# A change to a kernel

A Trainium2 kernel in raw Bass. Each change is traced through the code before it is run; then its result is given, and at the end why.

## The inputs

From the reference program:

~~~python
kernel_name = 'mk_flamingo_gated_d2_seqx_r4_4772d9'
~~~

The reference program's inputs, by name, type and shape:

~~~text
x: float32 [2, 1024, 256]
ctx_1024: float32 [2, 64, 256]
g_xattn: float32 [2]
g_ffn: float32 [2]
L0_xattn_Wq: float32 [256, 256]
L0_xattn_bq: float32 [256]
L0_xattn_Wk: float32 [256, 256]
L0_xattn_bk: float32 [256]
L0_xattn_Wv: float32 [256, 256]
L0_xattn_bv: float32 [256]
L0_ffn_gate_w: float32 [256, 16]
L0_ffn_w1: float32 [16, 256, 128]
L0_ffn_w3: float32 [16, 256, 128]
L0_ffn_w2: float32 [16, 128, 256]
L1_xattn_W: float32 [256, 512]
L1_xattn_b: float32 [256]
L1_ffn_w1_w: float32 [1024, 256]
L1_ffn_w1_s: float32 [1024]
L1_ffn_w2_w: float32 [1024, 256]
L1_ffn_w2_s: float32 [1024]
L1_ffn_h1_w: float32 [1024, 1024]
L1_ffn_h1_s: float32 [1024]
L1_ffn_h2_w: float32 [1024, 1024]
L1_ffn_h2_s: float32 [1024]
L1_ffn_w3_w: float32 [256, 1024]
L1_ffn_w3_s: float32 [256]
~~~

## The kernel

This version passes the check below. Parts that the changes do not touch are left out, as marked.

~~~python
from contextlib import ExitStack
import concourse.bass as bass
from concourse import mybir
F32 = mybir.dt.float32
F32R = mybir.dt.float32r
I32 = mybir.dt.int32
U32 = mybir.dt.uint32
F16 = mybir.dt.float16
BF16 = mybir.dt.bfloat16
ALU = mybir.AluOpType
ACT = mybir.ActivationFunctionType
AX = mybir.AxisListType
P = 128
D = 256
DK = D // P
T = 2048
NT = T // P
TG = 4
GN = TG * P
NG = NT // TG
NB = 2
KEYS = 64
E = 16
H = 128
TOPK = 2
# ... lines 26 to 28 left out
NPAN = FK + 2 * 2 * FK + DK * FK * P // PANEL
EXP_COLS = DK * 2 * H + D
EPS = 1e-5
NBLK = T * TOPK // P + E - 1
# ... lines 33 to 39 stand in the diff
R_BV, R_B1, R_S3, R_G, R_N = 0, 256, 512, 768, 772
DE = D + E
SC = KEYS + E
K_TRI, K_R = 0, P
K_B = K_R + P
K_E = K_B + NBLK
K_TOK = K_E + E
K_SEG = K_TOK + NT
K_N = K_SEG + E * NT
class Chain:
    def __init__(self, eng, sem):
        self.eng, self.sem, self.n = eng, sem, 0
    def __call__(self, ins):
        self.n += 1
        ins.then_inc(self.sem, 1)
    def done(self):
        self.eng.wait_ge(self.sem, self.n)
    def restart(self):
        self.done()
        self.eng.sem_clear(self.sem)
        self.n = 0
def flamingo_kernel(nc, x, ctxT, cols, rows, wq, wkT, wvT, gate, experts, w1T, w2T, panels, consts, identity, out):
    with ExitStack() as ctx:
# ... lines 63 to 73 left out
        def sem(name):
            return ctx.enter_context(nc.semaphore(name))
# ... lines 76 to 83 left out
        X, _ = place("X", [P, NT, D])
# ... lines 85 to 97 left out
        ident, _ = place("ident", [P, P])
        colv, _ = place("colv", [P, C_N])
        tg, _ = place("tg", [P, 4])
        w3s, _ = place("w3s", [P, D])
# ... lines 102 to 109 left out
        ones, _ = place("ones", [1, P])
# ... lines 111 to 113 left out
        perm, _ = place("perm", [P, NBLK], U32)
        eoff, _ = place("eoff", [1, NBLK + 1], I32)
# ... lines 116 to 121 left out
            def put(name, shape, dt=F32):
                size = 2 if dt in (F16, BF16) else 4
                for n in shape[1:]:
                    size *= n
                offset = top[0]
                top[0] += size + -size % 32
                assert top[0] <= end, (name, top[0], end)
                return nc.alloc_sbuf_tensor_at(name, shape, dt, offset=offset)
            return put
        e_off = w_end - 4 * LATE * PANEL
        put = over(e_off, b_end)
        EH, EL = put("EH", [P, E * EXP_COLS], F32R), put("EL", [P, E * EXP_COLS], F32R)
        put = over(w_off, e_off)
# ... lines 135 to 138 left out
        rowv = put("rowv", [1, R_N])
# ... lines 140 to 146 left out
        ones128 = put("ones128", [P, P])
        xT = put("xT", [P, 2, DK, GN])
        xb = put("xb", [P, 2, TG, D])
        NES = 6
        ES = put("ES", [P, NES, EXP_COLS])
        krep = put("krep", [P, P, TOPK * TG], F16)
        put = over(xt_off, sg_off)
        ohr = put("ohr", [P, NG, P, TOPK * TG], F16)
        put = over(sg_off, xn_off)
        bsg, bh = put("bsg", [P, 2, H]), put("bh", [P, 2, H])
        nm1 = put("nm1", [P, D])
        ld, ex, wden = (put(n, [P, NT]) for n in ("ld", "ex", "wden"))
        pblk, pslot = put("pblk", [P, TOPK, NT]), put("pslot", [P, TOPK, NT])
        rnk, pos16 = put("rnk", [P, NG, TOPK, TG]), put("pos16", [P, NG, TOPK, TG], F16)
        first = put("first", [P, TOPK, TG], BF16)
        kbrep, tok16 = put("kbrep", [P, NBLK, NT], F16), put("tok16", [P, NT], F16)
        put = over(sg_off, sg_off + 8 * 2 * H)
        pr = put("pr", [P, 2, TG, KEYS])
        put = over(wlo_off - 4 * 2 * PANEL, wlo_off)
        W1s = put("W1s", [P, DK, D])
        cmean = put("cmean", [P, DK * NB, P])
        put = over(xn_off, wlo_off - 4 * 2 * PANEL)
        pT = put("pT", [KEYS, GN])
        nmx, den = put("nmx", [P, TG]), put("den", [P, TG])
        eq, both = put("eq", [P, TOPK, NT, E], F16), put("both", [P, NT, E], F16)
        m8 = put("m8", [P, NT, 8])
        ix8 = put("ix8", [P, NT, 8], U32)
        ixf = put("ixf", [P, TOPK, NT])
        ohb = put("ohb", [P, TOPK, NBLK, NT], F16)
        kc = nc.alloc_sbuf_tensor_at("kc", [P, K_N], F32, offset=wlo_off)
        put = over(wlo_off + 4 * (K_N + -K_N % 8), wlo_off + 4 * 2 * PANEL)
        tri16, ones16 = (put(n, [P, P], F16) for n in ("tri16", "ones16"))
        pb16, pblk16 = put("pb16", [P, E], F16), put("pblk16", [P, TOPK, NT], F16)
        onesE = put("onesE", [P, E])
        mv1, mv2 = put("mv1", [P, TG, 2]), put("mv2", [P, TG, 2])
        veps1, veps2, mean2 = (put(n, [P, NT]) for n in ("veps1", "veps2", "mean2"))
        put = over(r_off, route_end)
# ... lines 184 to 191 stand in the diff
        bxh, bxl = put("bxh", [P, 2, DK, P], F32R), put("bxl", [P, 2, DK, P], F32R)
        bhh, bhl = put("bhh", [P, 2, H], F32R), put("bhl", [P, 2, H], F32R)
        outb = nc.alloc_sbuf_tensor_at("outb", [P, TG, D], F32, offset=bl_off)
        hA = [Ah[:, :].rearrange("p (k t) -> p k t", k=FK), Al[:, :].rearrange("p (k t) -> p k t", k=FK)]
        hB = [Bh[:, :].rearrange("p (k t) -> p k t", k=FK), Bl[:, :].rearrange("p (k t) -> p k t", k=FK)]
        bank = [psum(f"bank{i}") for i in range(8)]
        dma_x = [sem(f"dma_x{b}") for b in range(2)]
        dma_key, dma_q, dma_id, dma_v, dma_c, dma_w = (sem(n) for n in ("dma_key", "dma_q", "dma_id", "dma_v", "dma_c", "dma_w"))
        dma_pan = [sem(f"dma_pan{b}") for b in range(4)]
        dma_exp = [sem(f"dma_exp{b}") for b in range(NES)]
        dma_xb, dma_ys = [sem(f"dma_xb{b}") for b in range(2)], [sem(f"dma_ys{b}") for b in range(4)]
        dma_xg = [sem(f"dma_xg{b}") for b in range(4)]
        dma_yg = [sem(f"dma_yg{j}") for j in range(TG)]
        pool_own, dve_own = sem("pool_own"), sem("dve_own")
        pool_flag = sem("pool_flag")
        act_eh, pool_el, dve_el = sem("act_eh"), sem("pool_el"), sem("dve_el")
# ... lines 208 to 213 stand in the diff
        pe_xT, act_xT, dve_rk = sem("pe_xT"), sem("act_xT"), sem("dve_rk")
        dve_flag, act_pan, dve_pan = sem("dve_flag"), sem("act_pan"), sem("dve_pan")
        pool_late, dve_chk = sem("pool_late"), sem("dve_chk")
        dma_chk, dma_gen = [sem(f"dma_chk{b}") for b in range(2)], [sem(f"dma_gen{b}") for b in range(2)]
        ln_var, ln_rstd = ([sem(f"{n}{i}") for i in range(LN)] for n in ("ln_var", "ln_rstd"))
        pool_fac, act_xb, dve_x1 = sem("pool_fac"), sem("act_xb"), sem("dve_x1")
        pe_s, dve_s, act_p, dve_pn, pe_pT, act_pT, pe_lg, pe_o = (sem(n) for n in (
# ... lines 221 to 227 stand in the diff
                                        ("f_pe", "f_act", "f_h", "f_hh", "f_hl"))
        f_w3, f_w3r = [sem("f_w3a"), sem("f_w3b")], sem("f_w3r")
        f_out, f_dma = sem("f_out"), sem("f_dma")
        n_x2, n_T, n_h3, n_l3, n_row, n_p1, n_xn, n_T4, n_h4, n_l4 = (sem(n) for n in (
            "n_x2", "n_T", "n_h3", "n_l3", "n_row", "n_p1", "n_xn", "n_T4", "n_h4", "n_l4"))
        lo_ready, lo_used = sem("lo_ready"), sem("lo_used")
# ... lines 234 to 236 left out
        xb_dram = nc.dram_tensor("xb_dram", (T, D), F32, kind="Internal").ap()
        ys_dram = nc.dram_tensor("ys_dram", (NBLK * P, D), F32, kind="Internal").ap()
        def load_raw(eng, n):
            if n >= 4:
# ... lines 241 to 246 stand in the diff
        def panel(w):
            return Wr[:, w * PANEL:(w + 1) * PANEL], Wraw[:, w * PANEL:(w + 1) * PANEL]
        def tiles(g):
            return lambda j: X[:, (g % NG) * TG + j, :]
        def group(g):
            return X[:, (g % NG) * TG:(g % NG) * TG + TG, :]
        @block.sync
        def _(eng):
# ... lines 255 to 258 left out
            def rows_of(g):
                if g >= 2:
                    eng.wait_ge(dma_x[g % 2], 16 * (g // 2))
                eng.dma_start(X[:, g * TG:(g + 1) * TG, :], x_tiles[:, g * TG:(g + 1) * TG, :]).then_inc(dma_x[g % 2], 16)
# ... lines 263 to 274 left out
            eng.dma_start(kc[:, :], consts).then_inc(dma_c, 16)
            for g in range(2, NG):
                rows_of(g)
            for e in range(4, NES):
# ... lines 279 to 290 stand in the diff
            eng.wait_ge(pool_el, POOL_EL)
# ... lines 292 to 298 stand in the diff
                    eng.dma_start(ys_blocks(i - 2), yb[:, (i - 2) % 4, :]).then_inc(dma_ys[(i - 2) % 4], 16)
                if i >= 4 and i % 2 == 0 and i // 2 - 2 < NRAW:
                    load_raw(eng, i // 2 - 2)
            eng.wait_ge(b_y, NBLK)
            for j in range(TG):
                eng.wait_ge(dma_yg[j], 16 * TOPK)
# ... lines 305 to 333 left out
        def _(eng):
# ... lines 335 to 337 left out
            def factor1(g):
                ts = slice(g * TG, (g + 1) * TG)
                eng.wait_ge(ln_var[0], g + 1)
                eng.tensor_tensor(rstd1[:, ts], veps1[:, ts], mhalf[:, :], ALU.pow).then_inc(ln_rstd[0], 1)
            def factors2(g):
                ts = slice(g * TG, (g + 1) * TG)
                eng.wait_ge(ln_var[1], g + 1)
                eng.tensor_tensor(rstd2[:, ts], veps2[:, ts], mhalf[:, :], ALU.pow).then_inc(ln_rstd[1], 1)
# ... lines 346 to 351 stand in the diff
            def root(which, g):
                eng.wait_ge(ln_var[which], g + 1)
# ... lines 354 to 383 stand in the diff
                eng.indirect_dma_start(out=xg[:, i % 4, :], out_offset=None, in_=xb_dram,
                                       in_offset=bass.IndirectOffsetOnAxis(ap=perm[:, i:i + 1], axis=0)
                                       ).then_inc(dma_xg[i % 4], 16)
            def gather_rows(g):
# ... lines 388 to 395 left out
            def add_row(g):
                eng.wait_ge(n_T, g + 1)
                b = g // (NG // NB)
                eng.tensor_tensor(group(g), group(g), crow[:, b:b + 1, :].to_broadcast([P, TG, D]),
                                  ALU.add).then_inc(n_row, 1)
            def add_residual(g):
                eng.wait_ge(f_w3r, 2 * g + 3)
                eng.tensor_tensor(outb[:, :, :], outb[:, :, :], group(g), ALU.add).then_inc(f_out, 1)
            for b in range(4):
                eng.wait_ge(dma_ys[b], 16 * len(range(b, NBLK, 4)))
# ... lines 406 to 436 left out
        def statistics(eng, own, src, which, g, make=None):
# ... lines 438 to 443 left out
            for j in range(TG):
                make_next(j + 1)
                if make:
                    eng.wait_ge(own.sem, made[j])
# ... lines 448 to 454 left out
            eng.tensor_scalar(veps[:, which, :], mv[:, which, :, 1], EPS, None, ALU.add).then_inc(ln_var[which], 1)
        @block.vector
        def _(eng):
            own = Chain(eng, dve_own)
            def statistics1(g):
                eng.wait_ge(dma_x[g % 2], 16 * (g // 2) + 16)
                for j in range(TG):
                    own(eng.bn_stats(stats[:, j, :], tiles(g)(j)))
                own.done()
                for j in range(TG):
                    own(eng.bn_aggr(mv1[:, j, :], stats[:, j, :]))
                own.done()
                eng.tensor_scalar(veps1[:, g * TG:(g + 1) * TG], mv1[:, :, 1], EPS, None, ALU.add).then_inc(ln_var[0], 1)
            def rows_added(g):
                for q in range(2):
                    half = slice(g * TG + 2 * q, g * TG + 2 * q + 2)
                    eng.wait_ge(pe_o, 2 * g + q + 1)
                    eng.tensor_tensor(X[:, half, :], bank[4 + 2 * (g % 2) + q][:, :].rearrange("p (t d) -> p t d", t=2),
                                      X[:, half, :], ALU.add).then_inc(dve_x1, 1)
            def statistics2(g):
                ts = slice(g * TG, (g + 1) * TG)
                for j in range(TG):
                    eng.wait_ge(dve_x1, 2 * g + j // 2 + 1)
# ... lines 478 to 484 left out
                eng.tensor_scalar(veps2[:, ts], mv2[:, :, 1], EPS, None, ALU.add).then_inc(ln_var[1], 1)
            def logits_of(g):
                return bank[g % 2][:, 0:TG * SC].rearrange("p (t n) -> p t n", t=TG)
            def scores_shifted(g):
# ... lines 489 to 498 left out
                eng.reduce_max(nmx[:, :], pr[:, g % 2, :, :], AX.X, negate=True).then_inc(dve_s, 1)
            def weights_normalised(g):
                eng.wait_ge(act_p, TG * (g + 1))
                own(eng.reciprocal(den[:, :], den[:, :]))
                own.done()
                eng.tensor_tensor(pr[:, g % 2, :, :], pr[:, g % 2, :, :], den[:, :].unsqueeze(2).to_broadcast([P, TG, KEYS]),
                                  ALU.mult).then_inc(dve_pn, 1)
            c_e = kc[:, K_E:K_E + E]
            def two_largest(g):
# ... lines 508 to 521 left out
                eng.tensor_tensor(both[:, ts, :], eq[:, 0, ts, :], eq[:, 1, ts, :], ALU.add).then_inc(dve_both, 1)
            def rank_picked(g):
                ts = slice(g * TG, (g + 1) * TG)
                eng.wait_ge(pe_rank, g + 1)
                eng.tensor_tensor(rtmp[:, :, :, :], eq[:, :, ts, :],
                                  bank[g % 2][:, TG * SC:TG * (SC + E)].rearrange("p (t e) -> p t e", t=TG).unsqueeze(1)
                                  .to_broadcast([P, TOPK, TG, E]), ALU.mult).then_inc(dve_rk, 1)
            def row_hot(g):
# ... lines 530 to 536 left out
                if g == 0:
                    eng.wait_ge(act_rep, 1)
                eng.tensor_tensor(ohr[:, g, :, :], krep[:, :, :],
                                  pos16[:, g, :, :].rearrange("p r t -> p (r t)").unsqueeze(1).to_broadcast([P, P, TOPK * TG]),
                                  ALU.is_equal).then_inc(dve_ohr, 1)
            own(eng.memset(ones[:, :], 1.0))
            own(eng.memset(flagf[:, :], 0.0))
            own.done()
            eng.memset(ones128[:, :], 1.0).then_inc(dve_setup, 1)
            eng.wait_ge(dma_q, 16 * 2)
            own(eng.reduce_sum(wqs[:, :], Wq[:, :, :], AX.X))
            own.done()
            own(eng.tensor_scalar(wqs[:, :], wqs[:, :], 1.0 / D, None, ALU.mult))
            own.done()
            eng.tensor_tensor(Wq[:, :, :], Wq[:, :, :], wqs[:, :].unsqueeze(2).to_broadcast([P, DK, D]),
                              ALU.subtract).then_inc(dve_setup, 1)
            eng.wait_ge(pe_setup, PE_GM)
            for b in range(NB):
                ins = eng.scalar_tensor_tensor(QKx[:, :, b, KEYS:SC], bank[2][:, 0:E].unsqueeze(1).to_broadcast([P, DK, E]),
                                               -1.0 / D, gw[:, :, :], ALU.mult, ALU.add)
                if b < NB - 1:
                    own(ins)
            own.done()
            ins.then_inc(dve_setup, 1)
            statistics1(0)
# ... lines 562 to 579 stand in the diff
                two_largest(g)
                if g + 1 < NG:
                    weights_normalised(g + 1)
                rows_added(g)
                statistics2(g)
# ... lines 585 to 591 stand in the diff
            own(eng.tensor_tensor_scan(pinc[:, :], onesE[:, :], padf[:, :], 0.0, ALU.mult, ALU.add))
            own.done()
            own(eng.tensor_tensor(pb16[:, :], pinc[:, :], padf[:, :], ALU.subtract))
            own.done()
            own(eng.tensor_tensor(sbm[:, :, :, :].rearrange("p r t e -> p (r t) e"), eq[:, :, :, :].rearrange("p r t e -> p (r t) e"),
                                  pb16[:, :].unsqueeze(1).to_broadcast([P, TOPK * NT, E]), ALU.mult))
            own.done()
            own(eng.reduce_sum(pblk[:, :, :], sbm[:, :, :, :], AX.X))
            own.done()
            own(eng.tensor_tensor(pslot[:, :, :].rearrange("p r (g t) -> p r g t", g=NG),
                                  pblk[:, :, :].rearrange("p r (g t) -> p r g t", g=NG),
                                  rnk[:, :, :, :].rearrange("p g r t -> p r g t"), ALU.add))
# ... lines 604 to 608 left out
            eng.wait_ge(act_rep, 3)
            for r in range(TOPK):
                own(eng.tensor_tensor(ohb[:, r, :, :], kbrep[:, :, :],
                                      pblk16[:, r, :].unsqueeze(1).to_broadcast([P, NBLK, NT]), ALU.is_equal))
# ... lines 613 to 632 stand in the diff
                own(eng.tensor_scalar(wden[:, :], ex[:, :], 1.0, None, ALU.add))
                own.done()
                own(eng.reciprocal(wden[:, :], wden[:, :]))
                own.done()
                own(eng.tensor_scalar(wtop[:, :, 0], wden[:, :], tg[:, 2:3], None, ALU.mult))
                own.done()
                own(eng.tensor_tensor(wtop[:, :, 1], wtop[:, :, 0], ex[:, :], ALU.mult))
            def residual(t):
                if t == 0:
                    eng.wait_ge(pool_fac, NG)
                    eng.wait_ge(act_xb, NT)
                    own(eng.tensor_scalar(alpha[:, :], rstd2[:, :], tg[:, 2:3], 1.0, ALU.mult, ALU.add))
                    own(eng.tensor_scalar(beta[:, :], nmr2[:, :], tg[:, 2:3], None, ALU.mult))
                    own.done()
                own(eng.tensor_scalar(X[:, t, :], X[:, t, :], alpha[:, t:t + 1], beta[:, t:t + 1], ALU.mult, ALU.add))
            def context_weight(i):
                if i == 0:
                    eng.wait_ge(act_setup, ACT_LATE + 2)
                    own(eng.tensor_tensor(W1s[:, :, :], W1s[:, :, :], nm1[:, :].unsqueeze(1).to_broadcast([P, DK, D]), ALU.add))
                elif i == 1:
                    own.done()
                    own(eng.tensor_scalar(W1s[:, :, :], W1s[:, :, :], tg[:, 1:2], None, ALU.mult))
                elif i == 2:
                    own.done()
                    own(eng.tensor_copy(W1h[:, :, :], W1s[:, :, :]))
                elif i == 3:
                    own.done()
                    own(eng.tensor_tensor(W1l[:, :, :], W1s[:, :, :], W1h[:, :, :].bitcast(F32), ALU.subtract))
                    own.done()
# ... lines 662 to 665 left out
            def product(i, b):
                eng.wait_ge(b_si, i + 1)
                eng.tensor_tensor(bh[:, b, :], bank[2 + b][:, H:2 * H], bsg[:, b, :], ALU.mult).then_inc(b_h, 1)
            def low_h(i, b):
                eng.wait_ge(b_hh, i + 1)
                eng.tensor_tensor(bhl[:, b, :], bank[4 + b][:, 0:P], bhh[:, b, :].bitcast(F32),
                                  ALU.subtract).then_inc(b_hl, 1)
            def round_panel(w):
# ... lines 674 to 680 stand in the diff
                                  EH[:, e * EXP_COLS:(e + 1) * EXP_COLS].bitcast(F32), ALU.subtract).then_inc(dve_el, 1)
            eng.wait_ge(dve_perm, 2)
            for i in range(-1, NBLK + 1):
                if i + 1 < NBLK:
# ... lines 685 to 692 stand in the diff
                    round_panel((i - 9) // 2)
                if 1 <= i <= NBLK:
                    low_h(i - 1, (i - 1) % 2)
            own.done()
            def x2(g):
                def make(j):
                    eng.wait_ge(dma_yg[j], 16 * TOPK * g + 16 * TOPK)
                    own(eng.scalar_tensor_tensor(tiles(g)(j), xn[:, j, :], wtop[:, g * TG + j, 0:1], tiles(g)(j),
                                                 ALU.mult, ALU.add))
                    own.done()
                    eng.scalar_tensor_tensor(tiles(g)(j), y2[:, j, :], wtop[:, g * TG + j, 1:2], tiles(g)(j),
                                             ALU.mult, ALU.add).then_inc(n_x2, 1)
# ... lines 705 to 713 left out
                eng.tensor_scalar(veps[:, 2, :], mv[:, 2, :, 1], EPS, None, ALU.add).then_inc(ln_var[2], 1)
# ... lines 715 to 731 left out
            def normalise4(g):
# ... lines 733 to 735 left out
                for j in range(TG):
                    eng.tensor_scalar(xn[:, j, :], tiles(g)(j), mv[:, 3, j, 0:1], rstd[:, 3, j:j + 1],
                                      ALU.subtract, ALU.mult).then_inc(n_xn, 1)
# ... lines 739 to 752 left out
            def ffn(g, more, general):
                g3 = 3 * g
                for m in range(FK + 1):
                    if m < FK:
                        eng.wait_ge(f_act[m], g3 + 2)
                        eng.scalar_tensor_tensor(sg[:, m % 3, :], bank[2 * (m % 2) + 1][:, :], colv[:, C_S2 + m:C_S2 + m + 1],
                                                 sg[:, m % 3, :], ALU.mult, ALU.mult).then_inc(f_h[m], 1)
# ... lines 760 to 791 left out
                for q in range(2):
# ... lines 793 to 796 left out
                    if not more:
                        half = slice(2 * q, 2 * q + 2)
                        eng.wait_ge(f_w3r, 2 * g + q + 2)
                        eng.tensor_tensor(outb[:, half, :], outb[:, half, :], group(g)[:, half, :],
                                          ALU.add).then_inc(f_out, 1)
# ... lines 802 to 817 left out
        def _(eng):
            done = [0]
            def split_high(n):
                for e in range(done[0], min(E, done[0] + n)):
                    eng.wait_ge(dma_exp[e % NES], 16 * (e // NES + 1))
                    eng.activation(EH[:, e * EXP_COLS:(e + 1) * EXP_COLS], ES[:, e % NES, :],
                                   ACT.Copy).then_inc(act_eh, 1)
                done[0] += n
# ... lines 826 to 830 left out
            def columns_out(g, k):
# ... lines 832 to 834 left out
                eng.activation(xT[:, g % 2, k, :], bank[g if k and g < 2 else 3][:, :], ACT.Copy).then_inc(act_xT, 1)
            def weights_out(g):
# ... lines 837 to 839 left out
                eng.activation(pT[:, :], bank[2][0:KEYS, :], ACT.Copy).then_inc(act_pT, 1)
            def rows_normed(g):
# ... lines 842 to 844 left out
                for j in range(TG):
                    t = g * TG + j
                    eng.activation(xb[:, g % 2, j, :], X[:, t, :], ACT.Identity, bias=nmr2[:, t:t + 1],
                                   scale=rstd2[:, t:t + 1]).then_inc(act_xb, 1)
            eng.dma_start(ident[:, :], identity).then_inc(dma_id, 16)
            eng.dma_start(X[:, 0:TG, :], x_tiles[:, 0:TG, :]).then_inc(dma_x[0], 16)
            eng.dma_start(colv[:, :], cols).then_inc(dma_key, 16)
            eng.dma_start(rowv[:, :], rows).then_inc(dma_v, 16)
            eng.wait_ge(pe_setup, PE_KT)
            for d in range(DK):
                eng.activation(kT[:, d, :], bank[4][:, d * P:(d + 1) * P], ACT.Identity,
                               bias=colv[:, C_BK + d:C_BK + d + 1]).then_inc(act_setup, 1)
            columns_out(0, 0)
            eng.wait_ge(pe_setup, PE_QK)
            eng.activation(QKx[:, :, :, 0:KEYS], bank[5][:, 0:DK * P].rearrange("p (k b n) -> p k b n", k=DK, b=NB),
                           ACT.Copy).then_inc(act_setup, 1)
            columns_out(0, 1)
            eng.wait_ge(pe_setup, PE_QKB)
            eng.activation(qkb[:, :], bank[1][:, 0:P], ACT.Copy).then_inc(act_setup, 1)
            eng.wait_ge(pe_setup, PE_TG)
# ... lines 865 to 871 stand in the diff
            columns_out(1, 1)
            for b in range(NB):
                eng.wait_ge(pe_setup, PE_V + b)
                if b == 0:
                    eng.wait_ge(act_setup, ACT_TG)
# ... lines 877 to 903 stand in the diff
            eng.activation(ex[:, :], ld[:, :], ACT.Exp).then_inc(act_ex, 1)
            split_high(E)
            def high_x(i, b):
                eng.wait_ge(b_tx, i + 1)
                eng.activation(bxh[:, b, :, :].rearrange("p k n -> p (k n)"), bank[b][:, 0:DK * P],
                               ACT.Copy).then_inc(b_xh, 1)
# ... lines 910 to 912 left out
            def high_h(i, b):
                eng.wait_ge(b_th, i + 1)
                eng.activation(bhh[:, b, :], bank[4 + b][:, 0:P], ACT.Copy).then_inc(b_hh, 1)
            def rows_out(i, b):
# ... lines 917 to 919 left out
                eng.activation(yb[:, i % 4, :], bank[6 + b][:, 0:D], ACT.Copy).then_inc(b_ye, 1)
            eng.activation(unused[:, :], ones[:, 0:1], ACT.Silu)
            for i in range(-1, NBLK + 2):
                if i + 1 < NBLK:
                    high_x(i + 1, (i + 1) % 2)
                if 0 <= i < NBLK:
                    silu(i, i % 2)
                if 1 <= i <= NBLK:
                    high_h(i - 1, (i - 1) % 2)
                if 2 <= i <= NBLK + 1:
                    rows_out(i - 2, i % 2)
            for w in range(DVE_PAN, NPAN - LATE):
                raw_there(eng, w)
                to, raw = panel(w)
                eng.activation(to, raw, ACT.Copy).then_inc(act_pan, 1)
            def high(g, ready, done_sem):
                eng.wait_ge(ready, g + 1)
                for k in range(DK):
                    eng.activation(xTh[:, k, :], bank[6 + k][:, :], ACT.Copy).then_inc(done_sem, 1)
            def ffn(g, more):
                g3 = 3 * g
                for m in range(FK + 1):
                    if m < FK:
# ... lines 943 to 947 left out
                        eng.activation(sg[:, m % 3, :], bank[2 * (m % 2)][:, :], ACT.Silu,
                                       scale=colv[:, C_S1 + m:C_S1 + m + 1]).then_inc(f_act[m], 1)
                    if m > 0:
                        eng.wait_ge(f_h[m - 1], g + 1)
                        eng.activation(hA[0][:, m - 1, :], sg[:, (m - 1) % 3, :], ACT.Copy).then_inc(f_hh[m - 1], 1)
                for layer, c in ((1, C_H1), (2, C_H2)):
                    for m in range(FK):
# ... lines 955 to 959 left out
                        eng.activation(sg[:, (8 * layer + m) % 3, :], bank[m % 4][:, :], ACT.Gelu,
                                       scale=colv[:, c + m:c + m + 1]).then_inc(f_act[m], 1)
# ... lines 962 to 976 left out
        def _(eng):
            mm = eng.matmul
# ... lines 979 to 982 left out
            def keep_clock(dst, n):
                for _ in range(n):
                    mm(dst[:, 0:P], ident[:, :], ident[:, :], start=True, stop=True)
            eng.wait_ge(dve_setup, DVE_ONES)
# ... lines 987 to 993 left out
            ins.then_inc(pe_setup, 1)
            def columns(g, k):
                if k == 0:
                    eng.wait_ge(dma_x[g % 2], 16 * (g // 2) + 16)
                if k == 0 and g > 0:
                    eng.wait_ge(act_xT, DK * (g - 1) + (1 if g < 3 else DK))
                if k == 1 and g >= 2:
                    eng.wait_ge(act_xT, DK * g + 1)
# ... lines 1002 to 1008 left out
            ins.then_inc(pe_setup, 1)
            eng.wait_ge(dma_id, 16)
            columns(0, 0)
            eng.wait_ge(act_setup, ACT_KT + DK - 1)
            eng.wait_ge(dve_setup, DVE_WQ)
# ... lines 1014 to 1017 left out
            ins.then_inc(pe_setup, 1)
# ... lines 1019 to 1022 left out
            ins.then_inc(pe_setup, 1)
            def scores(g):
                b = g // (NG // NB)
                eng.wait_ge(act_xT, DK * (g + 1))
# ... lines 1027 to 1033 left out
            def weights_turned(g):
                eng.wait_ge(dve_pn, g + 1)
                if g > 0:
                    eng.wait_ge(act_pT, g)
                for j in range(TG):
                    ins = eng.transpose(bank[2][0:KEYS, j * P:(j + 1) * P], pr[:, g % 2, j, :], ident[:, :])
                ins.then_inc(pe_pT, 1)
            def attend(g):
                b = g // (NG // NB)
                if g >= 2:
                    eng.wait_ge(dve_x1, 2 * (g - 1))
                eng.wait_ge(act_pT, g + 1)
                for j in range(TG):
                    ins = mm(bank[g % 2][:, j * SC + KEYS:(j + 1) * SC], pT[:, j * P:(j + 1) * P], V[:, b, D:DE],
                             start=False, stop=True, skip_group_check=True)
                ins.then_inc(pe_lg, 1)
                for j in range(TG):
                    ins = mm(bank[4 + 2 * (g % 2) + j // 2][:, (j % 2) * D:(j % 2 + 1) * D], pT[:, j * P:(j + 1) * P],
# ... lines 1052 to 1054 left out
            def ranks(g):
                eng.wait_ge(dve_both, g + 1)
                dst = bank[g % 2][:, TG * SC:TG * (SC + E)]
                mm(dst, tri16[:, :], both[:, g * TG:(g + 1) * TG, :].rearrange("p t e -> p (t e)"),
                   start=False, stop=False, skip_group_check=True)
                for t in range(g * TG):
                    mm(dst.rearrange("p (t e) -> p t e", t=TG), ones16[:, :],
                       both[:, t:t + 1, :].to_broadcast([P, TG, E]), start=False, stop=False, skip_group_check=True)
                for j in range(TG - 1):
                    ins = mm(dst[:, (j + 1) * E:TG * E].rearrange("p (t e) -> p t e", t=TG - 1 - j), ones16[:, :],
# ... lines 1065 to 1070 stand in the diff
            eng.wait_ge(act_setup, ACT_QK)
            scores(0)
            for c in range(DK):
                dst = bank[6][:, c * P:(c + 1) * P]
                mm(dst, rowv[:, R_BV + c * P:R_BV + (c + 1) * P], ones[:, :], start=True, stop=False)
                for k in range(DK):
                    ins = mm(dst, WvT[:, k, c * P:(c + 1) * P], ctxTs[:, k, :], start=False, stop=k == DK - 1)
            ins.then_inc(pe_setup, 1)
# ... lines 1079 to 1084 stand in the diff
                dst = bank[7 - b][0:KEYS, :]
                for k in range(DK):
                    eng.transpose(dst[:, k * P:(k + 1) * P], VT[:, k, b * KEYS:(b + 1) * KEYS], ident[:, :])
                for k in range(DK):
# ... lines 1089 to 1130 stand in the diff
                if t == 0:
                    eng.wait_ge(dve_ohb, r + 1)
# ... lines 1133 to 1138 stand in the diff
                    eoff[0:1, i:i + n], engines=(mybir.EngineType.PE,), min_val=0, max_val=(E - 1) * EXP_COLS,
                    skip_runtime_bounds_check_because="DVE has bounded them")
                offsets.update({i + c: v for c, v in enumerate(values)})
            def x_columns(i, b):
                eng.wait_ge(dma_xg[i % 4], 16 * (i // 4) + 16)
                if i >= 2:
                    eng.wait_ge(b_xl, i - 1)
                for k in range(DK):
                    ins = eng.transpose(bank[b][:, k * P:(k + 1) * P], xg[:, i % 4, k * P:(k + 1) * P], ident[:, :])
                ins.then_inc(b_tx, 1)
# ... lines 1149 to 1157 left out
            def h_columns(i, b):
# ... lines 1159 to 1161 left out
                eng.transpose(bank[4 + b][:, 0:P], bh[:, b, :], ident[:, :]).then_inc(b_th, 1)
            def down(i, b, at_):
                eng.wait_ge(b_hl, i + 1)
                if i >= 2:
                    eng.wait_ge(b_ye, i - 1)
                w = bass.ds(at_ + 2 * DK * H, D)
# ... lines 1168 to 1179 stand in the diff
                    x_columns(i + 1, (i + 1) % 2)
                if i < NBLK:
                    gate_up(i, i % 2, offsets[i])
                if 1 <= i <= NBLK:
                    h_columns(i - 1, (i - 1) % 2)
                if 2 <= i <= NBLK + 1:
                    down(i - 2, i % 2, offsets[i - 2])
                if i % 4 == 2 and i + 2 < NBLK:
                    load_offsets(i + 2)
            def T3(g):
                if g > 0:
                    eng.wait_ge(n_l4, DK * g)
                for j in range(TG):
                    eng.wait_ge(n_x2, TG * g + j + 1)
                    for k in range(DK):
                        ins = eng.transpose(bank[6 + k][:, j * P:(j + 1) * P], tiles(g)(j)[:, k * P:(k + 1) * P],
                                            ident[:, :])
# ... lines 1197 to 1321 left out
            eng.wait_ge(b_ye, NBLK)
# ... lines 1323 to 1385 left out
~~~

## The check

Each version is built for the chip and then run in the instruction-level simulator with its race detector on. The run must end, and the outputs must be finite and agree with the reference within bounds. A version can fail by a data race, a semaphore race, a deadlock, NaN or inf, wrong values, a read of memory that it has not written, or a refusal by the build. The simulator fills memory that was never written with NaN and refuses most reads of bytes that still belong to an earlier tile. The race detector takes semaphore waits and drains, with what follows from them, as order. Queue order serves between TensorE's matmuls and transposes, except in the row-tile case below; on another engine it does not order a compute instruction's write after an earlier compute instruction's read, whatever the distance. It also counts as data races, when nothing orders them, two engines on one PSUM bank and 32-partition quadrant, reads included; two matmuls from different row tiles of one tiling mode into one bank and quadrant; and two Pool instructions in which different Q7 cores both read or both write the same 16 partitions, the cores being counted from each operand's start partition. A wait on an engine's compute instruction covers its earlier compute instructions. Most reads of SBUF or PSUM bytes last written under another tensor's name are refused, padding included.

## Change 1, to the kernel above

~~~diff
--- before.py
+++ after.py
@@ -33,7 +33,7 @@
 LATE = 16
 NRAW = 14
 DVE_PAN = 8
-POOL_EL = 12
+POOL_EL = 11
 BF_P = (1 << 14) + P
 NCHK = 11
 C_BQ, C_BK, C_S1, C_S2, C_H1, C_H2, C_N = 0, 2, 4, 12, 20, 28, 36
@@ -184,8 +184,7 @@
         rtmp, sbm = put("rtmp", [P, TOPK, TG, E]), put("sbm", [P, TOPK, NT, E], F16)
         cup = put("cup", [P, E], BF16)
         padf, pinc = put("padf", [P, E]), put("pinc", [P, E])
-        blk_eq = put("blk_eq", [1, NBLK, E])
-        esum = put("esum", [1, NBLK])
+        bexp, ecol = put("bexp", [P, E]), put("ecol", [P, 1])
         xg = nc.alloc_sbuf_tensor_at("xg", [P, 4, D], F32, offset=xn_off)
         yb = nc.alloc_sbuf_tensor_at("yb", [P, 4, D], F32, offset=xn_off + 4 * TG * D)
         put = over(xt_off, sg_off)
@@ -208,6 +207,7 @@
         act_rep = sem("act_rep")
         pe_setup, act_setup, dve_setup = sem("pe_setup"), sem("act_setup"), sem("dve_setup")
         PE_KT, PE_GM, PE_QK, PE_QKB, PE_TG, PE_VT, PE_V, PE_LATE = 1, 2, 3, 4, 5, 6, 7, 7 + NB
+        pe_eoff = sem("pe_eoff")
         ACT_KT, ACT_QK, ACT_QKB, ACT_TG, ACT_VT, ACT_V = 1, 1 + DK, 2 + DK, 3 + DK, 4 + DK, 5 + DK
         ACT_LATE = ACT_V + NB
         DVE_ONES, DVE_WQ, DVE_GW, DVE_K16, DVE_CM = 1, 2, 3, 4, 5
@@ -221,7 +221,7 @@
             "pe_s", "dve_s", "act_p", "dve_pn", "pe_pT", "act_pT", "pe_lg", "pe_o"))
         dve_k16, dve_both, pe_rank, dve_ohr, dve_ohb, pe_perm, dve_perm = (sem(n) for n in (
             "dve_k16", "dve_both", "pe_rank", "dve_ohr", "dve_ohb", "pe_perm", "dve_perm"))
-        dve_ld, act_ex = sem("dve_ld"), sem("act_ex")
+        dve_ld, act_ex, dve_ecol = sem("dve_ld"), sem("act_ex"), sem("dve_ecol")
         b_tx, b_xh, b_xl, b_gu, b_si, b_h, b_th, b_hh, b_hl, b_y, b_ye = (sem(f"b_{n}") for n in (
             "tx", "xh", "xl", "gu", "si", "h", "th", "hh", "hl", "y", "ye"))
         f_pe, f_act, f_h, f_hh, f_hl = ([sem(f"{k}{s}") for s in range(FK)] for k in
@@ -241,6 +241,7 @@
                 eng.wait_ge(dma_pan[n % 4], 16 * (n // 4))
             eng.dma_start(Wraw[:, 2 * n * PANEL:(2 * n + 2) * PANEL].rearrange("p (w n) -> p w n", w=2),
                           panels[2 * n:2 * n + 2].rearrange("w p n -> p w n")).then_inc(dma_pan[n % 4], 16)
+        rows_stored = [NG // 2, NG // 2 - 1 + TG]
         def raw_there(eng, w):
             n = w // 2
             eng.wait_ge(dma_pan[n % 4], 16 * (n // 4) + 16)
@@ -279,12 +280,20 @@
                 load_expert(e)
             weight(W2T[:, :, :], w2T, dma_w)
             weight(W1s[:, :, :], w1T, dma_w)
+            xb_tiles = xb_dram.rearrange("(t p) d -> p t d", p=P)
+            def store_rows(g, first, end):
+                eng.wait_ge(act_xb, TG * g + end)
+                eng.dma_start(xb_tiles[:, g * TG + first:g * TG + end, :],
+                              xb[:, g % 2, first:end, :]).then_inc(dma_xb[g % 2], 16)
             for e in range(NES, E):
                 load_expert(e)
-            for g in range(NG):
-                eng.wait_ge(act_xb, TG * (g + 1))
-                eng.dma_start(xb_dram.rearrange("(t p) d -> p t d", p=P)[:, g * TG:(g + 1) * TG, :],
-                              xb[:, g % 2, :, :]).then_inc(dma_xb[g % 2], 16)
+                if e == 11:
+                    store_rows(0, 0, TG)
+                if e == 13:
+                    store_rows(1, 0, TG)
+            store_rows(2, 0, TG)
+            for j in range(TG):
+                store_rows(NG - 1, j, j + 1)
             def ys_blocks(i):
                 return ys_dram.rearrange("(b p) d -> b p d", p=P)[i]
             eng.wait_ge(dve_perm, 2)
@@ -292,7 +301,7 @@
             eng.wait_ge(dve_el, E - POOL_EL)
             eng.wait_ge(act_setup, ACT_LATE + 2)
             for b in range(2):
-                eng.wait_ge(dma_xb[b], 16 * (NG // 2))
+                eng.wait_ge(dma_xb[b], 16 * rows_stored[b])
             for i in range(NBLK + 2):
                 if i >= 2:
                     eng.wait_ge(b_ye, i - 1)
@@ -346,6 +355,7 @@
                 eng.wait_ge(ln_rstd[1], g + 1)
                 eng.tensor_tensor(nmr2[:, ts], mean2[:, ts], rstd2[:, ts], ALU.mult).then_inc(pool_fac, 1)
             factor1(0)
+            factor1(1)
             for s in (*f_act, *f_hl, f_w3r):
                 eng.sem_inc(s, 1)
             eng.sem_inc(f_dma, 16)
@@ -354,30 +364,31 @@
                 eng.tensor_tensor(rstd[:, which, :], veps[:, which, :], mhalf[:, :], ALU.pow).then_inc(ln_rstd[which], 1)
             done = [0]
             def split_low(n):
-                for e in range(done[0], min(E, done[0] + n)):
+                for e in range(done[0], min(POOL_EL, done[0] + n)):
                     eng.wait_ge(act_eh, e + 1)
                     eng.tensor_tensor(EL[:, e * EXP_COLS:(e + 1) * EXP_COLS], ES[:, e % NES, :],
                                       EH[:, e * EXP_COLS:(e + 1) * EXP_COLS].bitcast(F32),
                                       ALU.subtract).then_inc(pool_el, 1)
                 done[0] += n
-            split_low(4)
-            factor1(1)
-            split_low(2)
+            split_low(1)
+            eng.wait_ge(dve_pn, 1)
+            split_low(1)
+            factor1(2)
+            split_low(1)
+            factor1(3)
+            split_low(1)
             for g in range(NG):
-                if 0 < g < NG - 1:
+                if 0 < g < NG:
                     eng.wait_ge(dve_ohr, g)
                     split_low(1)
                 if g < NG - 1:
                     eng.wait_ge(dve_pn, g + 2)
-                else:
-                    eng.wait_ge(dve_both, NG)
-                split_low(1)
-                if g + 2 < NG:
-                    factor1(g + 2)
+                    split_low(1)
                 factors2(g)
+            split_low(POOL_EL)
             eng.wait_ge(dve_perm, 1)
             for b in range(2):
-                eng.wait_ge(dma_xb[b], 16 * (NG // 2))
+                eng.wait_ge(dma_xb[b], 16 * rows_stored[b])
             for i in range(NBLK):
                 if i >= 4:
                     eng.wait_ge(b_tx, i - 3)
@@ -562,18 +573,18 @@
             own(eng.memset(onesE[:, :], 1.0))
             own(eng.memset(diff[:, :], 0.0))
             own(eng.memset(ones16[:, :], 1.0))
+            statistics1(1)
             eng.wait_ge(act_setup, ACT_QKB)
             scores_shifted(0)
-            statistics1(1)
+            statistics1(2)
+            weights_normalised(0)
             eng.wait_ge(dma_c, 16)
             eng.tensor_scalar(tri16[:, :], kc[:, K_TRI:K_TRI + P], 1.0, None, ALU.add).then_inc(dve_setup, 1)
-            weights_normalised(0)
-            statistics1(2)
+            statistics1(3)
             own(eng.reduce_sum(csum[:, :], ctxTs[:, :, :].rearrange("p k (b n) -> p (k b) n", b=NB), AX.X))
             own.done()
             eng.tensor_scalar(cmean[:, :, :], csum[:, :].unsqueeze(2).to_broadcast([P, DK * NB, P]), 1.0 / KEYS, None,
                               ALU.mult).then_inc(dve_setup, 1)
-            statistics1(3)
             for g in range(NG):
                 if g + 1 < NG:
                     scores_shifted(g + 1)
@@ -585,7 +596,7 @@
                 rank_picked(g)
                 row_hot(g)
             eng.wait_ge(pe_rank, NG + 1)
-            own(eng.tensor_scalar(cup[:, :], bank[3][:, 0:E], BF_P + (P - 1) / 2, None, ALU.add))
+            own(eng.tensor_scalar(cup[:, :], bank[2][:, P:P + E], BF_P + (P - 1) / 2, None, ALU.add))
             own.done()
             own(eng.tensor_scalar(padf[:, :], cup[:, :], float(-BF_P), None, ALU.add))
             own.done()
@@ -613,20 +624,19 @@
                 own.done()
                 eng.tensor_tensor(ohb[:, r, :, :], ohb[:, r, :, :], tok16[:, :].unsqueeze(1).to_broadcast([P, NBLK, NT]),
                                   ALU.mult).then_inc(dve_ohb, 1)
+            own(eng.tensor_scalar(bexp[:, :], pinc[:, :], 1.0 / P, kc[:, K_TOK:K_TOK + 1], ALU.mult, ALU.is_le))
+            own.done()
+            own(eng.reduce_sum(ecol[:, :], bexp[:, :], AX.X))
+            own.done()
+            eng.tensor_scalar(ecol[:, :], ecol[:, :], float(E - 1), float(EXP_COLS), ALU.min, ALU.mult).then_inc(dve_ecol, 1)
+            eng.wait_ge(pe_perm, 1)
+            eng.tensor_copy(perm[:, :], bank[2][:, 0:NBLK]).then_inc(dve_perm, 1)
+            eng.wait_ge(pe_eoff, 1)
+            eng.tensor_copy(eoff[:, 0:NBLK], bank[3][0:1, 0:NBLK]).then_inc(dve_perm, 1)
             eng.wait_ge(ln_rstd[1], NG)
             own(eng.tensor_tensor(ld[:, :], m8[:, :, 1], m8[:, :, 0], ALU.subtract))
             own.done()
             eng.tensor_tensor(ld[:, :], ld[:, :], rstd2[:, :], ALU.mult).then_inc(dve_ld, 1)
-            eng.wait_ge(pe_perm, 1)
-            eng.tensor_copy(perm[:, :], bank[2][:, 0:NBLK]).then_inc(dve_perm, 1)
-            own(eng.tensor_tensor(blk_eq[:, :, :], pinc[0:1, :].unsqueeze(1).to_broadcast([1, NBLK, E]),
-                                  kc[0:1, K_B:K_B + NBLK].unsqueeze(2).to_broadcast([1, NBLK, E]), ALU.is_le))
-            own.done()
-            own(eng.reduce_sum(esum[:, :], blk_eq[:, :, :], AX.X))
-            own.done()
-            own(eng.tensor_scalar(esum[:, :], esum[:, :], float(E - 1), float(EXP_COLS), ALU.min, ALU.mult))
-            own.done()
-            eng.tensor_copy(eoff[:, 0:NBLK], esum[:, :]).then_inc(dve_perm, 1)
             def row_weights():
                 own(eng.tensor_copy(slots[:, :, :], pslot[:, :, :]))
                 eng.wait_ge(act_ex, 1)
@@ -674,7 +684,6 @@
                 raw_there(eng, w)
                 to, raw = panel(w)
                 eng.tensor_copy(to, raw).then_inc(dve_pan, 1)
-            row_weights()
             for e in range(POOL_EL, E):
                 eng.wait_ge(act_eh, e + 1)
                 eng.tensor_tensor(EL[:, e * EXP_COLS:(e + 1) * EXP_COLS], ES[:, e % NES, :],
@@ -685,8 +694,10 @@
                     low_x(i + 1, (i + 1) % 2)
                 if 0 <= i < NBLK:
                     product(i, i % 2)
-                if i % 2 == 0 and i < 8:
-                    context_weight(i // 2)
+                if i == 0:
+                    row_weights()
+                if i % 2 == 0 and 2 <= i < 10:
+                    context_weight(i // 2 - 1)
                 if i % 2 == 0 and 0 <= i // 2 - 5 < NT:
                     residual(i // 2 - 5)
                 if i % 2 and 0 <= (i - 9) // 2 < DVE_PAN:
@@ -865,7 +876,6 @@
             eng.activation(tg[:, :], bank[7][:, 0:4], ACT.Tanh).then_inc(act_setup, 1)
             split_high(3)
             softmax_exp(0)
-            split_high(1)
             eng.wait_ge(pe_setup, PE_VT)
             eng.activation(VT[:, :, :].rearrange("p k n -> p (k n)"), bank[6][:, 0:DK * P], ACT.Copy).then_inc(act_setup, 1)
             columns_out(1, 0)
@@ -877,27 +887,31 @@
                 eng.activation(V[:, b, :], bank[7 - b][0:KEYS, 0:DE], ACT.Copy, scale=tg[0:KEYS, 0:1]).then_inc(act_setup, 1)
             weights_out(0)
             split_high(2)
-            eng.wait_ge(dma_c, 16)
-            eng.activation(krep[:, :, :], kc[:, K_R:K_R + P].unsqueeze(2).to_broadcast([P, P, TOPK * TG]),
-                           ACT.Copy).then_inc(act_rep, 1)
-            eng.activation(kbrep[:, :, :], kc[:, K_B:K_B + NBLK].unsqueeze(2).to_broadcast([P, NBLK, NT]),
-                           ACT.Copy).then_inc(act_rep, 1)
-            eng.activation(tok16[:, :], kc[:, K_TOK:K_TOK + NT], ACT.Copy).then_inc(act_rep, 1)
             for g in range(NG):
                 if g + 1 < NG:
                     softmax_exp(g + 1)
-                split_high(1)
+                if g == 0:
+                    eng.wait_ge(dma_c, 16)
+                    eng.activation(krep[:, :, :], kc[:, K_R:K_R + P].unsqueeze(2).to_broadcast([P, P, TOPK * TG]),
+                                   ACT.Copy).then_inc(act_rep, 1)
                 if g + 2 < NG:
                     columns_out(g + 2, 0)
                     columns_out(g + 2, 1)
                 split_high(1)
                 if g + 1 < NG:
                     weights_out(g + 1)
+                split_high(1)
+                if g == 1:
+                    eng.activation(kbrep[:, :, :], kc[:, K_B:K_B + NBLK].unsqueeze(2).to_broadcast([P, NBLK, NT]),
+                                   ACT.Copy).then_inc(act_rep, 1)
+                    eng.activation(tok16[:, :], kc[:, K_TOK:K_TOK + NT], ACT.Copy).then_inc(act_rep, 1)
+                if g == 2:
+                    eng.wait_ge(pe_setup, PE_LATE)
+                    eng.activation(nm1[:, :], bank[3][:, 0:D], ACT.Copy, scale=-1.0 / D).then_inc(act_setup, 1)
+                    eng.activation(w3s[:, :], bank[3][:, D:2 * D], ACT.Copy, scale=tg[:, 3:4]).then_inc(act_setup, 1)
                 rows_normed(g)
-                split_high(1)
-            eng.wait_ge(pe_setup, PE_LATE)
-            eng.activation(nm1[:, :], bank[0][:, 0:D], ACT.Copy, scale=-1.0 / D).then_inc(act_setup, 1)
-            eng.activation(w3s[:, :], bank[0][:, D:2 * D], ACT.Copy, scale=tg[:, 3:4]).then_inc(act_setup, 1)
+                if g < NG - 1:
+                    split_high(1)
             eng.wait_ge(pe_setup, PE_LATE + 1)
             eng.activation(crow[:, :, :].rearrange("p b d -> p (b d)"), bank[4][:, :], ACT.Copy, scale=tg[:, 1:2]).then_inc(act_setup, 1)
             eng.wait_ge(dve_ld, 1)
@@ -1065,6 +1079,13 @@
                              both[:, g * TG + j:g * TG + j + 1, :].to_broadcast([P, TG - 1 - j, E]),
                              start=False, stop=j == TG - 2, skip_group_check=True)
                 ins.then_inc(pe_rank, 1)
+            def row_products():
+                eng.wait_ge(dma_w, 16 * 2)
+                eng.wait_ge(dve_setup, DVE_CM)
+                eng.wait_ge(act_xT, DK * NG)
+                for k in range(DK):
+                    mm(bank[3][:, 0:D], ones128[:, :], W1s[:, k, :], start=k == 0, stop=k == DK - 1)
+                mm(bank[3][:, D:2 * D], ones[:, :], rowv[:, R_S3:R_S3 + D], start=True, stop=True).then_inc(pe_setup, 1)
             eng.wait_ge(dma_v, 16 * 2)
             mm(bank[7][:, 0:4], ones[:, :], rowv[:, R_G:R_G + 4], start=True, stop=True).then_inc(pe_setup, 1)
             eng.wait_ge(dve_setup, DVE_GW)
@@ -1079,6 +1100,7 @@
             columns(1, 0)
             eng.wait_ge(act_setup, ACT_QKB)
             columns(1, 1)
+            keep_clock(bank[2], 4)
             eng.wait_ge(act_setup, ACT_TG)
             eng.wait_ge(act_setup, ACT_VT)
             for b in range(NB):
@@ -1089,42 +1111,37 @@
                     ins = mm(dst[:, D:DE], VT[:, k, b * KEYS:(b + 1) * KEYS], QKx[:, k, 0, KEYS:SC], start=k == 0,
                              stop=k == DK - 1)
                 ins.then_inc(pe_setup, 1)
+            keep_clock(bank[2], 2)
             weights_turned(0)
             scores(1)
             eng.wait_ge(act_setup, ACT_V + NB - 1)
             attend(0)
             eng.wait_ge(dve_setup, DVE_K16)
             for g in range(NG):
-                if g + 1 < NG:
-                    keep_clock(bank[2], 4)
-                ranks(g)
                 if g + 2 < NG:
                     columns(g + 2, 0)
                     columns(g + 2, 1)
+                    keep_clock(bank[2], 2)
+                elif g + 1 < NG:
+                    row_products()
+                ranks(g)
                 if g + 1 < NG:
-                    keep_clock(bank[2], 4)
                     weights_turned(g + 1)
                 if g + 2 < NG:
                     scores(g + 2)
                 if g + 1 < NG:
                     attend(g + 1)
-            mm_counts = bank[3]
+            mm_counts = bank[2][:, P:P + E]
             for t in range(NT):
-                ins = mm(mm_counts[:, 0:E], ones16[:, :], both[:, t, :], start=t == 0, stop=t == NT - 1)
+                ins = mm(mm_counts, ones16[:, :], both[:, t, :], start=t == 0, stop=t == NT - 1)
             ins.then_inc(pe_rank, 1)
-            eng.wait_ge(dma_w, 16 * 2)
-            eng.wait_ge(dve_setup, DVE_CM)
-            for k in range(DK):
-                mm(bank[0][:, 0:D], ones128[:, :], W1s[:, k, :], start=k == 0, stop=k == DK - 1)
-            mm(bank[0][:, D:2 * D], ones[:, :], rowv[:, R_S3:R_S3 + D], start=True, stop=True).then_inc(pe_setup, 1)
-            eng.wait_ge(dve_x1, 2 * (NG - 1))
             for b in range(NB):
                 dst = bank[4][:, b * D:(b + 1) * D]
                 mm(dst, ones[:, :], rowv[:, R_B1:R_B1 + D], start=True, stop=False)
                 for k in range(DK):
                     ins = mm(dst, cmean[:, k * NB + b, :], W2T[:, k, :], start=False, stop=k == DK - 1)
             ins.then_inc(pe_setup, 1)
-            keep_clock(bank[5], 8)
+            keep_clock(bank[5], 6)
             eng.wait_ge(dve_ohr, NG)
             for n in range(TOPK * NT):
                 r, t = divmod(n, NT)
@@ -1133,6 +1150,8 @@
                 ins = mm(bank[2][:, 0:NBLK], ohr[:, t // TG, :, r * TG + t % TG], ohb[:, r, :, t], start=n == 0,
                          stop=n == TOPK * NT - 1)
             ins.then_inc(pe_perm, 1)
+            eng.wait_ge(dve_ecol, 1)
+            mm(bank[3][0:1, 0:NBLK], ecol[:, :], ident[:, 0:NBLK], start=True, stop=True).then_inc(pe_eoff, 1)
             def load_offsets(i):
                 n = min(4, NBLK - i)
                 _, values = nc.values_load_multi_w_load_instructions(
@@ -1168,12 +1187,11 @@
                 three(bank[6 + b][:, 0:D], (bhh[:, b, :], bhl[:, b, :]), (EH[:, w], EL[:, w]), True, True).then_inc(b_y, 1)
             offsets = {}
             eng.wait_ge(pool_el, POOL_EL)
-            keep_clock(bank[5], 30)
+            keep_clock(bank[5], 9)
             eng.wait_ge(act_setup, ACT_LATE + 2)
-            eng.wait_ge(dve_perm, 1)
-            x_columns(0, 0)
             eng.wait_ge(dve_perm, 2)
             load_offsets(0)
+            x_columns(0, 0)
             eng.wait_ge(dve_el, E - POOL_EL)
             for i in range(NBLK + 2):
                 if i + 1 < NBLK:
~~~

### Trace

1. Hunks in order.
- POOL_EL goes from 12 to 11.
- `blk_eq`, `esum` become `bexp` [P,16] and `ecol` [P,1].
- New semaphores `pe_eoff`, `dve_ecol`; new list `rows_stored`.
- Sync: stores of `xb` are interleaved with expert loads, and the last group is stored in four pieces.
- Pool: `factor1` and `split_low` are reordered.
- DVE: `statistics1` is reordered; `cup` reads bank 2 columns 128..143; block offsets come through `ecol` and bank 3; `ld` moves after the copies; `row_weights` moves into the block loop, and `context_weight` moves to i=2,4,6,8 in it.
- ACT: splits, `krep`, `kbrep`, `tok16` move; `nm1` and `w3s` now read bank 3 at g=2.
- PE: `row_products` writes bank 3 at g=2; counts go to bank 2; the `dve_x1` wait is removed; a new matmul writes `bank[3][0:1, 0:NBLK]`; `x_columns(0, 0)` moves after `load_offsets(0)`.

2. Space and offset arithmetic. `bexp` needs 64 bytes and `ecol` pads to 32, against 3008+192 before, so the region shrinks. NBLK = 32+15 = 47, which fits 128 partitions. `padf` is rounded to multiples of 128 by the bf16 step at 2^14, so `pinc/128` is an integer. Provided token column 0 holds p (`consts` is not printed), the comparison equals the old one. `ecol` is at most 15*768 = 11520, exact in fp32, and `ecol.T @ ident` puts row i in column i. `ecol` is fully written before `dve_ecol`. Values and operands hold.

3. Expert ring. Do loads, splits and stores block each other? ACT splits 3, then 2, then three in each of g=0..2 (8, 11, 14), then the rest. Pool reaches 4 before its loop, then e4 (g=0), e5,e6 (g=1), e7,e8 (g=2), e9 (g=3), e10. Reusing a slot of six for load e requires the low split of e-6: load 11 needs five's split after `dve_ohr` 1; load 13 needs seven's after `dve_ohr` 2; load 15 needs nine's after `dve_ohr` 3. ACT needs e11 and e12 in g=2 and e14 in g=3. Each producer lies earlier than its consumer. The guard inside `load_expert` is not printed.

4. Stores. Slot 0 gets groups 0 and 2: 2 DMAs, `rows_stored[0]` = 2. Slot 1 gets group 1 and four pieces: 5, and 4//2-1+4 = 5. Store 0 follows load 11 and needs `act_xb` 4 from ACT g=0; store 1 follows load 13 and needs 8. Pieces of group 3 wait for 13..16. Waiting for the full 80 avoids reading a partial count of shared increments.

5. DVE statistics back to back. `statistics1(1)` overwrites `mv1`, which the untracked `tensor_scalar` into `veps1` reads. Between them stands `own.done()` after the new `bn_stats` instructions, later on the same engine, so the wait covers that reader. `ln_rstd[0]` for groups 2 and 3 comes from `factor1(2)` and `factor1(3)`, before the Pool loop. No cycle appears.

6. Removed `eng.wait_ge(dve_x1, 2 * (NG - 1))`. Bank 4 must be free of `rows_added(2)` before the crow matmuls, and bank 5 before `keep_clock(bank[5], 6)`. `ranks(3)` waits for `dve_both` 4, raised by `two_largest(3)`, which DVE issues after `rows_added(2)`. That wait replaces the removed one.

7. Bank 2. `keep_clock(bank[2], 4)` follows PE's wait on DVE_GW, which ends the DVE read of columns 0..15. Later clock matmuls follow `attend`, which waits `act_pT`, so ACT has left the bank. Counts start after `attend(3)`. The permutation matmuls in columns 0..46 first wait `dve_ohb` 1, issued after `cup` read 128..143. Closed by that wait.

8. Setup counts. PE increments reach 8 after V; `row_products` gives 9 = PE_LATE, crow 10. ACT's `nm1`, `w3s`, crow are 9, 10, 11 = ACT_LATE+2. `row_products` first waits `act_xT` 8, so the column copies out of bank 3 have ended. Its write of bank 3 is ordered.

9. Bank 3 a second time. ACT at g=2, after `weights_out(3)`, executes `eng.activation(nm1[:, :], bank[3][:, 0:D], ...)` and the `w3s` read of columns 256..511. PE later issues `mm(bank[3][0:1, 0:NBLK], ecol[:, :], ident[:, 0:NBLK], ...)`. What makes the second wait for the first? The bytes overlap at partition 0, columns 0..46, and both `nm1` and `w3s` share bank and quadrant 0.

10. Candidate orders, from PE's side:
- `attend(3)`: `act_pT` 4, raised by `weights_out(3)`, before `nm1` on ACT.
- `ranks(3)`: `dve_both` 4, a DVE event.
- `dve_ohr` 4, `dve_ohb` 1 and 2, `dve_ecol` 1: all DVE events.
- `act_setup` ACT_LATE+2, the wait that would cover `nm1` and `w3s`, comes only after `keep_clock(bank[5], 9)`, later than the matmul.

11. DVE might carry ACT's progress instead. Its last waits on ACT before `ecol` are `act_p` up to 16 (`softmax_exp(3)`, start of ACT g=2) and `act_rep` 3 (`tok16`, ACT g=1). Both precede `nm1`. `act_ex` is waited only in `row_weights`, now inside the block loop. `ln_rstd[1]` moved behind the eoff copy, and Pool's `factors2(3)` needs at most `act_eh` 10 (e9 split), raised in ACT g=1. So no printed path orders the ACT reads before the matmul. Left-out lines in `row_hot` and before `act_rep` could hold further waits, but none printed reaches ACT past `weights_out(3)`. The Trainium skill's PSUM page treats TensorE write against ScalarE read on one bank and quadrant as a collision and asks for a semaphore by bank; the likely distance in time is no order.

12. Remaining moves. `row_weights` at i=0 waits `act_ex`, which ACT raises before its block loop; `slots` is written before the last `b_hl`, and the final `dma_ys` waits follow that. `context_weight` 0..3 runs at i=2,4,6,8 and its last ends in `own.done()`. `x_columns(0, 0)` after `dve_perm` 2 and ACT_LATE+2 is later than before. These hold.

13. Weighing: no deadlock or value fault emerges. The one exposed pair is the eoff matmul into bank 3 against ACT's `nm1`/`w3s` reads, unordered on the printed waits, and the detector judges by waits. The forecast is a data race on bank 3; hidden lines are the main doubt.

Verdict before the run: it fails with a data race (chance of passing: 22 in 100).

### Result

The version failed with a data race.

~~~text
PsumBankConflict: PSUM bank conflict (core 0): PE WRITE(bank3) and the earlier Activation READ(bank3) both use PSUM bank 3, partitions 0-31, and nothing orders them: the earlier instruction is Activation instruction #66 and engine PE is only synchronized with Activation instructions through #63.
Prior Instruction I-3946 : ACT Activation out=[dt.float32@w3s_68_set:[[256, 128], [1, 256]]] in=[dt.float32@bank3_set+256:[[512, 128], [1, 256]], 0, dt.float32@tg_67_set+3:[[4, 128], [1, 1]], 0] func=ActivationFunctionType.Copy  update:S[act_setup]++1
Current Instruction I-5500 :  PE Matmult wait:S[dve_ecol]>=1 out=[dt.float32@bank3_set:[[512, 1], [1, 47]]] in=[dt.float32@ident_65_set:[[128, 128], [1, 47]], dt.float32@ecol_153_set:[[1, 128], [1, 1]]] start_tensor_calc=True stop_tensor_calc=True tile_size=(128, 32) tile_position=(0, 0)  update:S[pe_eoff]++1
~~~

## Trying a fix

Steps 9 to 11 found it: Activation #66 is the `w3s` read; PE reaches #63. PE needs `act_setup` 10, `ACT_LATE + 1`. Same slip: moved `ld` reads `m8`, bytes 3648..4159 past `xn_off`, after `dve_perm`, while `xg` slot 3 covers 3072..4095; Pool needs `dve_ld`.

~~~diff
--- before.py
+++ after.py
@@ -388,4 +388,5 @@
             split_low(POOL_EL)
             eng.wait_ge(dve_perm, 1)
+            eng.wait_ge(dve_ld, 1)
             for b in range(2):
                 eng.wait_ge(dma_xb[b], 16 * rows_stored[b])
@@ -1151,4 +1152,5 @@
                          stop=n == TOPK * NT - 1)
             ins.then_inc(pe_perm, 1)
+            eng.wait_ge(act_setup, ACT_LATE + 1)
             eng.wait_ge(dve_ecol, 1)
             mm(bank[3][0:1, 0:NBLK], ecol[:, :], ident[:, 0:NBLK], start=True, stop=True).then_inc(pe_eoff, 1)
~~~

Count 10 is raised by `w3s` itself, so both bank 3 reads end before the matmul. `dve_ld` 1 follows the `m8` read, so no gather overwrites it. Neither wait closes a cycle: ACT reaches `w3s` without the offsets, and `ld` needs only the PE copies and Pool's `factors2(3)`, issued before its new wait. Space and counts stay. A further fault behind left-out overlays is the main remaining doubt. Chance of passing: 84 in 100.

The patched version passed the check.

The run confirms that the check passes with both waits; the patched version was not run on a chip. It does not show that the `m8` overlap alone fails. The bank 3 wait cures its fault. The `dve_ld` wait adds more order than needed: only slot 3 shares bytes, so a wait before gather 3 would do; gathers 0 to 2 lose their overlap with `ld`. "the PE copies" is wrong: DVE copies, after `pe_perm` and `pe_eoff`.

## Why change 1 failed

Two engines on one PSUM bank and 32-partition quadrant need a wait between them, even when the columns are disjoint, as for the reported `w3s` read (the `nm1` read shares columns 0..46 as well): the check states it and the Trainium skill's PSUM page agrees. Before the change, blocks were counted on DVE without PSUM, and the row products lay in bank 0, whose next user `x_columns` followed the `ACT_LATE + 2` wait. For SBUF the printed offsets give a second rule: a gather may write bytes only after their last reader. There `ld` used to precede `dve_perm` 1 on DVE, so Pool's wait covered it.

On a chip an actual overlap in the bank would raise `PSUM_COLLISION` and spoil the read; whether timing produces one is not run.

The trace in hindsight. The forecast was right, with the real cause. Steps 9 to 11 decided it, and the message settles step 11's doubt about left-out waits for this pair.

Step 13 is false in "The one exposed pair": the gather into `xg` slot 3 and the moved read of `m8` are also unordered on the printed waits. Step 1 lists the move of `ld`, and no later step compares its operands with the tensors that take over their bytes. The failing run did not report that pair, and the patched version orders it.

Step 7 is false in "Later clock matmuls follow `attend`": the `keep_clock(bank[2], 2)` before `weights_turned(0)` precedes `attend(0)`. It is safe because it comes after PE's `DVE_GW` wait and before ACT's first `pT` read of bank 2.

The counts 8, 11, 14 of step 3, 5 and 80 of step 4, 9 and 11 of step 8 recount correctly. Steps 2 and 3 leaned on unprinted `consts` and `load_expert`.

To carry over. When scratch results move into a PSUM bank, list the last readers and writers of that bank and quadrant on the other engines and find, for each, a wait that the new writer meets, directly or through another engine, before it writes; disjoint columns in one bank and quadrant do not excuse a missing one. When a read moves behind a semaphore increment, check which writers that increment releases onto its bytes.
